# A change to a kernel

A Trainium2 kernel in raw Bass. Each change is traced through the code before it is run; then its result is given, and at the end why.

## The inputs

From the reference program:

~~~python
kernel_name = 'mk_adaln_d1_jaxref_r4_bde05e'
_drawn_inputs = setup_inputs
def setup_inputs(seed: int=0):
    np.random.seed(seed)
    _w = jnp.asarray
    def _L0_attn_setup():
        import jax, jax.numpy as jnp
        import numpy as np
        ROPE_THETA = 10000.0
        def _apply_rope(x, theta=ROPE_THETA):
            L, d_k = (x.shape[-2], x.shape[-1])
            inv_freq = 1.0 / theta ** (jnp.arange(0, d_k, 2, dtype=jnp.float32) / d_k)
            ang = jnp.arange(L, dtype=jnp.float32)[:, None] * inv_freq[None, :]
            ang = jnp.repeat(ang, 2, axis=-1)
            xr = x.reshape(x.shape[:-1] + (d_k // 2, 2))
            rot = jnp.stack((-xr[..., 1], xr[..., 0]), axis=-1).reshape(x.shape)
            return x * jnp.cos(ang) + rot * jnp.sin(ang)
        key = jax.random.key(seed)
        k1, k2, k3 = jax.random.split(key, 3)
        B, L, D = (2, 512, 512)
        std_qkv = np.sqrt(2.0 / (D + 3 * D)).astype(np.float32)
        std_o = np.sqrt(2.0 / (D + D)).astype(np.float32)
        return {'x': jax.random.normal(k1, (B, L, D), dtype=jnp.float32), 'W_qkv': jax.random.normal(k2, (3 * D, D), dtype=jnp.float32) * std_qkv, 'W_o': jax.random.normal(k3, (D, D), dtype=jnp.float32) * std_o}
    _L0_attn_in = _L0_attn_setup()
    def _L0_ffn_setup():
        import jax, jax.numpy as jnp
        import numpy as np
        TOP_K = 2
        key = jax.random.key(seed)
        k0, k1, k2, k3 = jax.random.split(key, 4)
        B, S, D, E, H = (4, 256, 512, 16, 256)
        x = jax.random.normal(k0, (B, S, D), jnp.float32) * 0.02
        Wg = jax.random.normal(k1, (E, D), jnp.float32) * 0.02
        balance_bias = jnp.zeros((E,), jnp.float32)
        W1 = jax.random.normal(k2, (E, D, H), jnp.float32) * 0.02
        W2 = jax.random.normal(k3, (E, H, D), jnp.float32) * 0.02
        return {'x': x, 'Wg': Wg, 'balance_bias': balance_bias, 'W1': W1, 'W2': W2}
    _L0_ffn_in = _L0_ffn_setup()
    _L0_c = _w((lambda *s: np.random.randn(*s).astype(np.float32) * 0.05)(4, 512))
    _L0_wmod = _w((lambda *s: np.random.randn(*s).astype(np.float32) * 0.05)(512, 6 * 512) * 512 ** (-0.5))
    _d = {'L0_attn_x': _L0_attn_in['x'], 'L0_attn_W_qkv': _L0_attn_in['W_qkv'], 'L0_attn_W_o': _L0_attn_in['W_o'], 'L0_ffn_Wg': _L0_ffn_in['Wg'], 'L0_ffn_balance_bias': _L0_ffn_in['balance_bias'], 'L0_ffn_W1': _L0_ffn_in['W1'], 'L0_ffn_W2': _L0_ffn_in['W2'], 'L0_c': _L0_c, 'L0_wmod': _L0_wmod}
    _x0 = _d['L0_attn_x']
    _d['L0_attn_x'] = jax.random.normal(jax.random.fold_in(jax.random.key(seed), 1), (4, 1024, 512), dtype=_x0.dtype)
    del _x0
    return _d
def setup_inputs(seed=0):
    import zlib
    import numpy as np
    out = dict(_drawn_inputs(seed))
    spreads = {'L0_ffn_balance_bias': (0.0, 0.8)}
    factors = {'L0_attn_W_qkv': 3.076,
     'L0_attn_W_o': 2.773,
     'L0_ffn_Wg': 4.448,
     'L0_ffn_W1': 4.239,
     'L0_ffn_W2': 4.152}
    for name, (base, spread) in spreads.items():
        noise = np.random.default_rng([zlib.crc32(name.encode()), seed]).standard_normal(out[name].shape)
        drawn = base * np.exp(spread * noise) if base else spread * noise
        out[name] = jnp.asarray(drawn.astype(out[name].dtype))
    for name, factor in factors.items():
        out[name] = (out[name] * factor).astype(out[name].dtype)
    return out
~~~

## The kernel

This version passes the check below. Parts that the changes do not touch are left out, as marked.

~~~python
import concourse.bass as bass
from concourse import mybir
from contextlib import ExitStack
B, L, D, H = 4, 1024, 512, 16
DH = D // H
E, F = 16, 256
P = 128
NT = L // P
TT = B * NT
C = D // P
HG = 4
G = H // HG
QC = 512
NQC = L // QC
EPS = 1e-5
SCALE = 1.0 / float(DH) ** 0.5
MROW = 3 * DH
# ... lines 18 to 33 stand in the diff
assert len(PAIRS) == STEPS and NM == 2 * STEPS
PROJECT = {project_step(i, t): (i, t) for i in range(GROUPS) for t in range(NT)}
TURN = {step + 2: it for step, it in PROJECT.items()}
# ... lines 37 to 53 stand in the diff
LOAD_MOD2 = {STEPS * (G * b + G - 1): b for b in range(B)}
LOAD_RES = {step - 2: bt for step, bt in SECOND.items()}
# ... lines 56 to 59 left out
    if step in SCORE:
        uses.append(("max", NM * SCORE[step][0] + SCORE[step][1]))
    for kind, table in (("norm", NORM_C), ("turn", TURN), ("max_turn", MAX_TURN), ("out", SECOND),
                        ("second_t", SECOND_T), ("logits", SECOND_L)):
        if step in table:
            major, minor = table[step]
            uses.append((kind, (2 if kind == "max_turn" else NT) * major + minor))
    if step in SCORE:
        uses.append(("max", NM * SCORE[step][0] + SCORE[step][1] + 1))
    if step in PROJECT:
        uses.append(("project", NT * PROJECT[step][0] + PROJECT[step][1]))
    return uses
RING = [use for step in TIMELINE for use in uses_of(step)]
PLACE = {use: k for k, use in enumerate(RING)}
BANK = {use: k % BANKS for k, use in enumerate(RING)}
# ... lines 75 to 77 left out
def adaln_block(nc, x, w_qkv_t, w_o_t, wg_t, bal, w1, w2, c_t, w_mod, ident, masks, rope, k_ones,
# ... lines 79 to 81 left out
    ALU, ACT, AX = mybir.AluOpType, mybir.ActivationFunctionType, mybir.AxisListType
# ... lines 83 to 89 left out
    with ctx:
        def sem(name):
            return ctx.enter_context(nc.semaphore(name))
# ... lines 93 to 96 left out
        def keep(name, shape, dt=f32):
            return ctx.enter_context(nc.sbuf_tensor(name, shape, dt))
        ident_f = keep("ident_f", [P, P])
        logits = keep("logits", [P, TT, E])
        with ExitStack() as part:
            def sb(name, shape, dt=f32):
                return part.enter_context(nc.sbuf_tensor(name, shape, dt))
            w_parts = sb("w_parts", [P, 2, 2, C, 384], f32r)
# ... lines 105 to 121 stand in the diff
            x_res = sb("x_res", [P, D])
            x_hat = sb("x_hat", [P, D])
# ... lines 124 to 130 stand in the diff
            mean_var = sb("mean_var", [P, 2, 2])
            rstd = sb("rstd", [P, 2, 2])
# ... lines 133 to 140 stand in the diff
            c_exp = sb("c_exp", [P, C, B])
# ... lines 142 to 157 stand in the diff
            raw_mod_in = [sem("raw_mod_in0"), sem("raw_mod_in1")]
            const_ready, w_lo_out, w_hi_out = sem("const_ready"), sem("w_lo_out"), sem("w_hi_out")
            silu_step, mod_ps, mod_step, mod_ready, mod_out = (
                sem("silu_step"), sem("mod_ps"), sem("mod_step"), sem("mod_ready"), sem("mod_out"))
            with nc.Block() as block:
# ... lines 163 to 169 stand in the diff
                    for k in range(6):
                        if k >= 2:
                            sp.wait_ge(mod_ps, k - 1)
                        sp.dma_start(raw_mod[k % 2], w_mod[:, :, k, :]).then_inc(raw_mod_in[k % 2], 16)
                    for k in range(6):
                        sp.wait_ge(mod_ready, k + 1)
                        sp.dma_start(mod_dram[k, :, :], mod_row[k]).then_inc(mod_out, 16)
# ... lines 177 to 183 stand in the diff
                            pool.wait_ge(w_split, 1)
                        pool.dma_start(raw_w, w_qkv_t[:, 2 * half:2 * half + 2, :]).then_inc(raw_w_in, 16)
                        pool.wait_ge(w_split_hi, half + 1)
                        nc.gpsimd.tensor_tensor(w_lo_stage[half], raw_w,
                                                w_hi_stage[:, 2 * half:2 * half + 2, :].bitcast(f32),
# ... lines 189 to 194 stand in the diff
                        act.wait_ge(raw_w_in, 16 * (half + 1))
                        nc.scalar.copy(w_hi_stage[:, 2 * half:2 * half + 2, :], raw_w).then_inc(w_split_hi, 1)
                    act.wait_ge(w_split, 2)
                    for half in range(2):
# ... lines 199 to 247 left out
                def _(pe):
                    pe.wait_ge(silu_step, 4)
                    for k in range(6):
# ... lines 251 to 253 left out
                        for c in range(C):
                            mm = nc.tensor.matmul(ring[0:B, k % 2, :], c_den[:, c, :], raw_mod[k % 2][:, c, :],
                                                  start=(c == 0), stop=(c == C - 1))
                        mm.then_inc(mod_ps, 1)
            mod1_in, mod2_in = sem("mod1_in"), sem("mod2_in")
            w_parts_in = [sem("w_parts_in0"), sem("w_parts_in1")]
            x_in_s = [sem("x_in0"), sem("x_in1")]
            stat_step, rstd_step, rstd_ready = sem("stat_step"), sem("rstd_step"), sem("rstd_ready")
            stat_ready, x_hat_ready, h_ready = sem("stat_ready"), sem("x_hat_ready"), sem("h_ready")
# ... lines 263 to 273 stand in the diff
            x_hat2, h2_ready = sem("x_hat2"), sem("h2_ready")
# ... lines 275 to 281 stand in the diff
                    def load_w(i):
                        if i == 0:
                            sp.wait_ge(w_lo_out, 16 * 2 * G)
                            sp.wait_ge(w_hi_out, 16 * G)
# ... lines 286 to 301 left out
                    def load_mod2(b):
                        if b:
                            sp.wait_ge(h2_ready, b * NT)
                        for k in (GA, SB, CB):
                            sp.dma_start(mod_b[:, k, :], mod_dram[k, b:b + 1, :].to_broadcast([P, D]))\
                                .then_inc(mod2_in, 16)
                    def load_residual(b, t):
                        u = b * NT + t
# ... lines 310 to 326 stand in the diff
                        if i >= 2:
                            sp.wait_ge(st_ps, STEPS * (i - 1))
                        sp.dma_start(stack_t[MROW:MROW + 2 * HG, i % 2, 0, :, half * QC:half * QC + QC].bitcast(f32),
                                     max_row[MROW:MROW + 2 * HG, :].bitcast(f32).unsqueeze(1).to_broadcast([2 * HG, HG, QC]))\
                            .then_inc(max_in, 16)
                    for step in TIMELINE:
# ... lines 333 to 337 left out
                            load_x(*LOAD_X[step])
                        if step in LOAD_W:
# ... lines 340 to 347 stand in the diff
                            b, t = SECOND_STAT[step]
                            sp.wait_ge(x1_ready, b * NT + t + 1)
# ... lines 350 to 357 left out
                def _(pe):
                    def bank_free(use):
# ... lines 360 to 362 left out
                        kind, u = RING[k]
# ... lines 364 to 402 left out
                    def turn(i, t):
# ... lines 404 to 406 left out
                        for s in range(2):
                            mm = nc.tensor.transpose(ring[:, BANK[use], s * P:s * P + P],
                                                     rope_a[:, t % 2, s * P:s * P + P], ident_f[:, :])
                        mm.then_inc(turn_ps, 1)
                    def score_rows(i, m):
                        h, qt, kc = MAXES[m]
                        use = ("max", NM * i + m)
                        width = min((qt + 1) * P - kc * 512, 512)
# ... lines 415 to 419 left out
                        mm = nc.tensor.matmul(ring[:, BANK[use], 0:width],
# ... lines 421 to 423 left out
                        if diagonal:
                            mm = nc.tensor.matmul(ring[:, BANK[use], width - P:width], ident_b[:, :],
                                                  masks_b[:, 0, :], start=False, stop=True)
# ... lines 427 to 433 stand in the diff
                                                     max_tok[:, t, :], ident_f[:, :])
# ... lines 435 to 441 stand in the diff
                            pe.wait_ge(max_in, 16 * (2 * i + qc + 1))
                        if step >= 2:
                            pe.wait_ge(exp_ready, step - 1)
                        for j in range(2):
                            h = 2 * hp + j
                            mm = nc.tensor.matmul(pair[:, step % 2, j, q0:QC],
# ... lines 448 to 450 left out
                            if diagonal:
                                mm = nc.tensor.matmul(pair[:, step % 2, j, q0:q0 + P], ident_b[:, :],
                                                      masks_b[:, 1, :], start=False, stop=True)
# ... lines 454 to 475 stand in the diff
                        pe.wait_ge(y_ready, 2 * (G * b + G - 1) + t // (NT // 2) + 1)
                        bank_free(use)
                        for g in range(G):
                            mm = nc.tensor.matmul(ring[:, BANK[use], :], y_t[:, g, t * P:t * P + P], w_out[:, g, :],
                                                  start=(g == 0), stop=(g == G - 1))
                        mm.then_inc(o_ps, 1)
                    def second_turn(b, t):
# ... lines 483 to 485 left out
                        for c in range(C):
                            mm = nc.tensor.transpose(ring[:, BANK[use], c * P:c * P + P],
                                                     h2[:, c * P:c * P + P], ident_f[:, :])
                        mm.then_inc(h2t_ps, 1)
                    def gate_logits(b, t):
# ... lines 491 to 493 left out
                        for c in range(C):
                            mm = nc.tensor.matmul(ring[:, BANK[use], 0:E], h2_t[:, c, :], w_gate[:, c, :],
                                                  start=(c == 0), stop=(c == C - 1))
                        mm.then_inc(logit_ps, 1)
                    for step in TIMELINE:
# ... lines 499 to 506 left out
                        if step in MAX_TURN:
                            turn_max(*MAX_TURN[step])
                        if step in SECOND:
                            out_projection(*SECOND[step])
                        if step in SECOND_T:
# ... lines 512 to 518 stand in the diff
                        if step in PROJECT:
                            project(*PROJECT[step])
# ... lines 521 to 533 stand in the diff
                        if b:
                            act.wait_ge(qkv_ps, NT * (G * b - 1) + t + 1)
                        nc.scalar.copy(h_hi[:, :, t * P:t * P + P],
                                       ring[:, BANK[use], :].rearrange("p (c n) -> p c n", c=C)).then_inc(ht_hi, 1)
                    def values_of(i, t):
# ... lines 539 to 555 stand in the diff
                        act.wait_ge(max_ps, 2 * i + half + 1)
                        if i or half:
# ... lines 558 to 574 stand in the diff
                        if b or t:
                            act.wait_ge(logit_ps, b * NT + t)
                        nc.scalar.copy(h2_t[:, :, :].rearrange("p c n -> p (c n)"), ring[:, BANK[use], :])\
                            .then_inc(h2t_ready, 1)
                    def take_logits(b, t):
                        use = ("logits", b * NT + t)
                        act.wait_ge(logit_ps, b * NT + t + 1)
                        nc.scalar.copy(logits[:, b * NT + t, :], ring[:, BANK[use], 0:E]).then_inc(logit_ready, 1)
                    act.wait_ge(w_lo_out, 16 * 2 * G)
# ... lines 584 to 589 stand in the diff
                            high_parts(*TURN[step])
                        if step in MAX_TURN:
                            rows_of_max(*MAX_TURN[step])
                        if step in SECOND_T:
                            second_turned(*SECOND_T[step])
                        if step in SECOND_L:
# ... lines 596 to 601 stand in the diff
                def _(dve):
                    def maximum(i, m):
# ... lines 604 to 630 stand in the diff
                            dve.wait_ge(rstd_ready, u - 1)
# ... lines 632 to 651 left out
                    def low_norm(b, t):
                        u = b * NT + t
                        use = ("norm", u)
                        cols = slice(t * P, t * P + P)
                        dve.wait_ge(ht_hi, u + 1)
                        nc.vector.tensor_tensor(h_lo[:, :, cols], ring[:, BANK[use], :].rearrange("p (c n) -> p c n", c=C),
# ... lines 658 to 669 stand in the diff
                        use = ("project", u)
                        dve.wait_ge(v_ready, u + 1)
                        if u >= 2:
# ... lines 673 to 695 stand in the diff
                        if t == 0:
# ... lines 697 to 711 left out
                    def second_normalise(b, t):
# ... lines 713 to 722 left out
                        nc.vector.scalar_tensor_tensor(out=h2[:, :], in0=h2[:, :],
                                                       scalar=rstd2[:, u % 2, 1:2], in1=mod_b[:, SB, :],
                                                       op0=ALU.mult, op1=ALU.add).then_inc(h2_ready, 1)
# ... lines 726 to 733 stand in the diff
                            normalise(*NORM_B[step])
                        if step in SECOND_STAT:
# ... lines 736 to 743 stand in the diff
                            low_parts(*TURN[step])
                        if step in SECOND:
                            gate_output(*SECOND[step])
                        if step in SCORE:
# ... lines 748 to 788 left out
        with ExitStack() as part:
            def sb(name, shape, dt=f32):
                return part.enter_context(nc.sbuf_tensor(name, shape, dt))
# ... lines 792 to 806 left out
            with ExitStack() as inner:
                def tmp(name, shape, dt=f32):
                    return inner.enter_context(nc.sbuf_tensor(name, shape, dt))
# ... lines 810 to 828 left out
                tiles = tmp("tiles", [P, E])
# ... lines 830 to 840 left out
                tok_ps = inner.enter_context(nc.psum_tensor("tok_ps", [P, SLOTS], f32))
# ... lines 842 to 972 left out
            with ExitStack() as inner:
                def ips(name, shape):
                    return inner.enter_context(nc.psum_tensor(name, shape, f32))
# ... lines 976 to 1153 left out
def _constants(np):
    ident = np.eye(P, dtype=np.float32)
    later = np.triu(np.ones((P, P), np.float32), 1) * np.float32(-1e30)
    masks = np.ascontiguousarray(np.stack([later, later.T], 1))
    inv = np.float32(1.0) / np.float32(10000.0) ** (np.arange(0, DH, 2, dtype=np.float32) / np.float32(DH))
# ... lines 1159 to 1165 stand in the diff
    rows = lambda n: np.ascontiguousarray(np.broadcast_to(np.arange(n, dtype=np.float32), (P, n)))
    tok_ids = np.ascontiguousarray(np.arange(TT * P, dtype=np.float32).reshape(TT, P).T)
    earlier = np.triu(np.ones((P, P), np.float32), 1)
    return dict(ident=ident, masks=masks, rope=rope, k_ones=k_ones, counts=rows(P),
# ... lines 1170 to 1195 left out
~~~

## The check

Each version is built for the chip and then run in the instruction-level simulator with its race detector on. The run must end, and the outputs must be finite and agree with the reference within bounds. A version can fail by a data race, a semaphore race, a deadlock, NaN or inf, wrong values, a read of memory that it has not written, or a refusal by the build. The simulator fills memory that was never written with NaN and refuses most reads of bytes that still belong to an earlier tile.

## Change 1, to the kernel above

~~~diff
--- before.py
+++ after.py
@@ -18,16 +18,17 @@
 STEPS = 24
 GROUPS = B * G
 BANKS = 3
+PROBS = 3
 PRIMED = 1
 def project_step(i, t):
-    return STEPS * (i - 1) + 3 * t - 7
+    return STEPS * (i - 1) + 3 * t - 13
 def norm_step(b, t):
     return project_step(G * b, t) - 4
 def second_step(b, t):
     last = STEPS * (G * b + G - 1)
     return last + 12 + 3 * t if t < NT // 2 else last + STEPS + 3 + 3 * (t - NT // 2)
-PAIRS = [(qc, hp, kt) for qc in range(NQC) for hp in range(2) for kt in range(4 * (qc + 1))]
-BLOCK_END = {n: 2 * qc + hp for n, (qc, hp, kt) in enumerate(PAIRS) if kt == 4 * qc + 3}
+PAIRS = [(qc, kt, hp) for qc in range(NQC) for kt in range(4 * (qc + 1)) for hp in range(2)]
+CHUNK_END = {n: qc for n, (qc, kt, hp) in enumerate(PAIRS) if kt == 4 * qc + 3 and hp}
 MAXES = [(h, qt, kc) for qt in range(NT) for h in range(HG) for kc in range(qt // 4 + 1)]
 NM = len(MAXES)
 HALF_MAXES = [sum(qt < 4 for h, qt, kc in MAXES), NM]
@@ -37,17 +38,20 @@
 NORM_A = {norm_step(b, t): (b, t) for b in range(B) for t in range(NT)}
 NORM_B = {step + 1: bt for step, bt in NORM_A.items()}
 NORM_C = {step + 2: bt for step, bt in NORM_A.items()}
-MAX_FROM = {i: STEPS * (i - 1) + 4 for i in range(GROUPS)}
+MAX_FROM = {i: STEPS * (i - 1) + 1 for i in range(GROUPS)}
 SCORE = {MAX_FROM[i] + m // 2: (i, m - m % 2) for i in range(GROUPS) for m in range(NM)}
 MAX_COMBINE = {MAX_FROM[i] + HALF_MAXES[half] // 2: (i, half) for i in range(GROUPS) for half in range(2)}
-MAX_TURN = {step + 1: ih for step, ih in MAX_COMBINE.items()}
-TAKE = {STEPS * i + n + 1: (i, k) for i in range(GROUPS) for n, k in BLOCK_END.items()}
-SCALE_Y = {step + 1: (i, k // 2) for step, (i, k) in TAKE.items() if k % 2}
+MAX_SUM = {step + 1: ih for step, ih in MAX_COMBINE.items()}
+MAX_PARTS = {step + 2: ih for step, ih in MAX_COMBINE.items()}
+MAX_TURN = {step + 3: ih for step, ih in MAX_COMBINE.items()}
+TAKE = {STEPS * i + n + 1: (i, qc) for i in range(GROUPS) for n, qc in CHUNK_END.items()}
 SECOND = {second_step(b, t): (b, t) for b in range(B) for t in range(NT)}
 SECOND_STAT = {step + 1: bt for step, bt in SECOND.items()}
 SECOND_H = {step + 2: bt for step, bt in SECOND.items()}
 SECOND_T = {step + 3: bt for step, bt in SECOND.items()}
 SECOND_L = {step + 4: bt for step, bt in SECOND.items()}
+STACK_OUT = {step: (i, t // 2) for step, (i, t) in TURN.items() if t % 2}
+STACK_IN = {step + 1: ij for step, ij in STACK_OUT.items()}
 LOAD_X = {step - 2: bt for step, bt in NORM_A.items()}
 LOAD_W = {project_step(i, 0) - (10 if i else 5): i for i in range(GROUPS)}
 LOAD_MOD1 = {norm_step(b, 0) - 4: b for b in range(B)}
@@ -105,17 +109,16 @@
             h_hi = sb("h_hi", [P, C, L], f32r)
             h_lo = sb("h_lo", [P, C, L], f32r)
             stack_t = sb("stack_t", [P, 2, 2, HG, L], f32r)
-            parts = sb("parts", [P, 2, 4, 2 * P], f32r)
+            parts = sb("parts", [P, 4, 2 * P], f32r)
             v_tok = sb("v_tok", [P, 2, NT, HG, DH])
-            probs = sb("probs", [P, 2, 2, QC])
+            probs = sb("probs", [P, PROBS, 2, QC])
             y_t = sb("y_t", [P, G, L])
             w_out = sb("w_out", [P, G, D])
             w_gate = sb("w_gate", [P, C, E])
-            trig = sb("trig", [P, 2, NT, DH])
+            trig = sb("trig", [P, 2, 2, NT, DH])
             masks_b = sb("masks_b", [P, 2, P], bf16)
             ident_b = sb("ident_b", [P, P], bf16)
             k_ones_sb = sb("k_ones_sb", [P, HG])
-            ones = sb("ones", [P, DH])
             neg_half = sb("neg_half", [P, 1])
             mod_b = sb("mod_b", [P, 5, D])
             x_in = sb("x_in", [P, 2, D])
@@ -124,7 +127,6 @@
             x1 = sb("x1", [P, D])
             h2 = sb("h2", [P, D])
             h2_t = sb("h2_t", [P, C, P])
-            r_den = sb("r_den", [P, QC])
             rope_a = sb("rope_a", [P, 2, 2 * P])
             rope_b = sb("rope_b", [P, 2 * P])
             stats = sb("stats", [P, 2, 6])
@@ -133,8 +135,11 @@
             stats2 = sb("stats2", [P, 2, 6])
             mean_var2 = sb("mean_var2", [P, 2, 2])
             rstd2 = sb("rstd2", [P, 2, 2])
-            neg_max = sb("neg_max", [P, NT, HG])
-            neg_max2 = sb("neg_max2", [P, NT // 2, HG])
+            neg_max = sb("neg_max", [P, 3, NT // 2, HG])
+            row_den = sb("row_den", [P, 3, NT // 2, HG])
+            den_at = sb("den_at", [P, 2, NT // 2, HG])
+            neg_all = sb("neg_all", [P, NT // 2, HG])
+            log_den = sb("log_den", [P, NT // 2, HG])
             max_tok = sb("max_tok", [P, NT // 2, MROW + 2 * HG])
             max_row = sb("max_row", [P, QC], f32r)
             c_sb = sb("c_sb", [P, C, B])
@@ -142,16 +147,16 @@
             c_den = sb("c_den", [P, C, B])
             ring = part.enter_context(nc.psum_tensor("ring", [P, BANKS, 512], f32))
             pair = part.enter_context(nc.psum_tensor("pair", [P, 2, 2, 512], f32))
-            yd_ps = part.enter_context(nc.psum_tensor("yd_ps", [P, QC], f32))
+            y_ps = part.enter_context(nc.psum_tensor("y_ps", [P, QC], f32))
             raw_w = y_t[:, :, :].rearrange("p g l -> p (g l)")[:, 0:2 * 1536].rearrange("p (c n) -> p c n", c=2)
             w_hi_stage = w_parts[:, :, :, :, :].rearrange("p a k c n -> p (a k c n)")\
                 .rearrange("p (c n) -> p c n", c=C)
             w_lo_stage = [buf[:, :, :].rearrange("p c l -> p (c l)")[:, 0:2 * 1536].rearrange("p (c n) -> p c n", c=2)
                           for buf in (h_hi, h_lo)]
-            raw_mod = [probs[:, :, :, :].rearrange("p a b q -> p (a b) q"),
+            raw_mod = [probs[:, 0:2, :, :].rearrange("p a b q -> p (a b) q"),
                        mod_b[:, 0:4, :]]
             mod_row = [x_in[0:B, 0, :], x_in[0:B, 1, :], x_res[0:B, :], x_hat[0:B, :], x1[0:B, :], h2[0:B, :]]
-            mod_sign, mod_size = r_den[0:B, :], h2_t[0:B, :, :].rearrange("p c n -> p (c n)")
+            mod_sign, mod_size = max_row[0:B, :].bitcast(f32), h2_t[0:B, :, :].rearrange("p c n -> p (c n)")
             masks_f = rope_a[:, 0, :].rearrange("p (k n) -> p k n", k=2)
             const_in = sem("const_in")
             raw_w_in, w_split_hi, w_split = sem("raw_w_in"), sem("w_split_hi"), sem("w_split")
@@ -163,7 +168,7 @@
                 @block.sync
                 def _(sp):
                     for k, (dst, src) in enumerate([(ident_f[:, :], ident), (masks_f[:, :, :], masks),
-                                                    (trig[:, :, :, :], rope), (k_ones_sb[:, :], k_ones),
+                                                    (trig[:, :, :, :, :], rope), (k_ones_sb[:, :], k_ones),
                                                     (w_out[:, :, :], w_o_t), (w_gate[:, :, :], wg_t),
                                                     (c_sb[:, :, :], c_t)]):
                         sp.dma_start(dst, src).then_inc(const_in, 16)
@@ -177,7 +182,6 @@
                     sp.wait_ge(mod_out, 96)
                 @block.gpsimd
                 def _(pool):
-                    nc.gpsimd.memset(ones[:, :], 1.0).then_inc(const_ready, 1)
                     nc.gpsimd.memset(neg_half[:, :], -0.5).then_inc(const_ready, 1)
                     for half in range(2):
                         if half:
@@ -189,6 +193,7 @@
                                                 ALU.subtract).then_inc(w_split, 1)
                 @block.scalar
                 def _(act):
+                    nc.scalar.preload_act_table_set("natural_log_exp_and_others")
                     act.wait_ge(const_in, 112)
                     nc.scalar.activation(c_exp[:, :, :], c_sb[:, :, :], ACT.Exp, scale=-1.0).then_inc(silu_step, 1)
                     for half in range(2):
@@ -263,11 +268,13 @@
             ht_ps, ht_hi, ht_lo = sem("ht_ps"), sem("ht_hi"), sem("ht_lo")
             qkv_ps, rope_terms, v_ready, roped = sem("qkv_ps"), sem("rope_terms"), sem("v_ready"), sem("roped")
             turn_ps, parts_hi, parts_lo = sem("turn_ps"), sem("parts_hi"), sem("parts_lo")
-            stack_in = [sem("stack_in0"), sem("stack_in1")]
-            s_ps, s_read, max_step, max_ps, max_rows, max_in = (
-                sem("s_ps"), sem("s_read"), sem("max_step"), sem("max_ps"), sem("max_rows"), sem("max_in"))
-            st_ps, exp_ready, pv_done, yd_taken, r_ready, y_ready = (
-                sem("st_ps"), sem("exp_ready"), sem("pv_done"), sem("yd_taken"), sem("r_ready"), sem("y_ready"))
+            stack_out, stack_in = sem("stack_out"), [sem("stack_in0"), sem("stack_in1")]
+            s_ps, s_max, s_read, max_ps, max_rows, max_in = (
+                sem("s_ps"), sem("s_max"), sem("s_read"), sem("max_ps"), sem("max_rows"), sem("max_in"))
+            neg_ready, den_exp, den_scaled, den_ready, log_ready, parts_of_max = (
+                sem("neg_ready"), sem("den_exp"), sem("den_scaled"), sem("den_ready"), sem("log_ready"), sem("parts_of_max"))
+            neg_all_ready, shift_ready = sem("neg_all_ready"), sem("shift_ready")
+            st_ps, exp_ready, pv_done, y_ready = sem("st_ps"), sem("exp_ready"), sem("pv_done"), sem("y_ready")
             o_ps, o_gated, x1_ready, res_in = sem("o_ps"), sem("o_gated"), sem("x1_ready"), sem("res_in")
             stat2_step, stat2_ready, rstd2_step, rstd2_ready = (
                 sem("stat2_step"), sem("stat2_ready"), sem("rstd2_step"), sem("rstd2_ready"))
@@ -275,7 +282,8 @@
             h2t_ps, h2t_ready, logit_ps, logit_ready = (
                 sem("h2t_ps"), sem("h2t_ready"), sem("logit_ps"), sem("logit_ready"))
             x1_out, h2_out = sem("x1_out"), sem("h2_out")
-            PIECES = 3 * HG
+            PIECES = 6
+            stack_dram = nc.dram_tensor("stack_dram", [GROUPS * G, P, 4, 2 * P], f32, kind="Internal").ap()
             with nc.Block() as block:
                 @block.sync
                 def _(sp):
@@ -310,17 +318,20 @@
                         if u:
                             sp.wait_ge(x1_ready, u)
                         sp.dma_start(x_res[:, :], x_tiles[u, :, :]).then_inc(res_in, 16)
+                    def parts_to_dram(i, j):
+                        sp.wait_ge(parts_lo, NT * i + 2 * j + 2)
+                        sp.dma_start(stack_dram[G * i + j, :, :, :], parts[:, :, :].bitcast(f32)).then_inc(stack_out, 16)
                     def stack_parts(i, j):
-                        sp.wait_ge(parts_lo, NT * i + 2 * j + 2)
+                        sp.wait_ge(stack_out, 16 * (G * i + j + 1))
                         if i >= 2:
-                            last = STEPS * (i - 2) + (18 + 2 * j if j < 2 else STEPS)
-                            sp.wait_ge(st_ps, last)
+                            sp.wait_ge(st_ps, STEPS * (i - 2) + (12 + 4 * j if j < 2 else STEPS))
+                        if G * i + j >= 2:
+                            sp.wait_ge(stack_in[j % 2], 16 * PIECES * (2 * i + j // 2))
                         cols = slice(2 * P * j, 2 * P * j + 2 * P)
-                        for h in range(HG):
-                            rows = slice(DH * h, DH * h + DH)
-                            for k, pieces in enumerate((slice(0, 4, 2), slice(1, 3), slice(0, 4, 3))):
-                                sp.dma_start(stack_t[DH * k:DH * k + DH, i % 2, :, h, cols].bitcast(f32),
-                                             parts[rows, j % 2, pieces, :].bitcast(f32))\
+                        for k, pieces in enumerate(((0, 2), (1, 2), (0, 3))):
+                            for s, piece in enumerate(pieces):
+                                sp.dma_start(stack_t[DH * k:DH * k + DH, i % 2, s, :, cols].bitcast(f32),
+                                             stack_dram[G * i + j, :, piece, :].rearrange("(h d) n -> d h n", d=DH))\
                                     .then_inc(stack_in[j % 2], 16)
                     def stack_max(i, half):
                         sp.wait_ge(max_rows, 2 * i + half + 1)
@@ -340,8 +351,10 @@
                             load_w(LOAD_W[step])
                         if step in LOAD_RES:
                             load_residual(*LOAD_RES[step])
-                        if step in TURN and TURN[step][1] % 2:
-                            stack_parts(TURN[step][0], TURN[step][1] // 2)
+                        if step in STACK_OUT:
+                            parts_to_dram(*STACK_OUT[step])
+                        if step in STACK_IN:
+                            stack_parts(*STACK_IN[step])
                         if step in MAX_TURN:
                             stack_max(*MAX_TURN[step])
                         if step in SECOND_STAT:
@@ -427,7 +440,7 @@
                         mm.then_inc(s_ps, 1)
                     def turn_max(i, half):
                         use = ("max_turn", 2 * i + half)
-                        pe.wait_ge(max_step, 3 * (2 * i + half + 1))
+                        pe.wait_ge(parts_of_max, 2 * (2 * i + half + 1))
                         bank_free(use)
                         for t in range(NT // 2):
                             mm = nc.tensor.transpose(ring[0:MROW + 2 * HG, BANK[use], t * P:t * P + P],
@@ -435,7 +448,7 @@
                         mm.then_inc(max_ps, 1)
                     def score_columns(step):
                         i, n = divmod(step, STEPS)
-                        qc, hp, kt = PAIRS[n]
+                        qc, kt, hp = PAIRS[n]
                         q0 = max(0, kt * P - qc * QC)
                         diagonal = kt * P >= qc * QC
                         if kt == 0 and hp == 0:
@@ -454,22 +467,18 @@
                         mm.then_inc(st_ps, 1)
                     def values(step):
                         i, n = divmod(step, STEPS)
-                        qc, hp, kt = PAIRS[n]
+                        qc, kt, hp = PAIRS[n]
                         q0 = max(0, kt * P - qc * QC)
                         first, last = kt == 0, kt == 4 * qc + 3
-                        if n == 0:
+                        if n == 1:
                             pe.wait_ge(v_ready, NT * (i + 1))
                         pe.wait_ge(exp_ready, step + 1)
-                        if first and (i or n):
-                            pe.wait_ge(yd_taken, 2 * (4 * i + 2 * qc + hp))
-                        for j in range(2):
-                            at = 64 * hp + 32 * j
-                            nc.tensor.matmul(yd_ps[at:at + 32, q0:QC], v_tok[:, i % 2, kt, 2 * hp + j, :],
-                                             probs[:, step % 2, j, q0:QC], start=first, stop=last)
-                        for j in range(2):
-                            at = 64 - 64 * hp + 32 * j
-                            mm = nc.tensor.matmul(yd_ps[at:at + 32, q0:QC], ones[:, :],
-                                                  probs[:, step % 2, j, q0:QC], start=first, stop=last)
+                        if first and (i or qc):
+                            pe.wait_ge(y_ready, 2 * i + qc)
+                        for h in range(HG):
+                            mm = nc.tensor.matmul(y_ps[DH * h:DH * h + DH, q0:QC], v_tok[:, i % 2, kt, h, :],
+                                                  probs[:, (step - 1 + h // 2) % PROBS, h % 2, q0:QC],
+                                                  start=first, stop=last)
                         mm.then_inc(pv_done, 1)
                     def out_projection(b, t):
                         use = ("out", b * NT + t)
@@ -512,7 +521,7 @@
                             second_turn(*SECOND_T[step])
                         if step in SECOND_L:
                             gate_logits(*SECOND_L[step])
-                        if 0 <= step - 1 < STEPS * GROUPS:
+                        if 0 <= step - 1 < STEPS * GROUPS and step % 2 == 0:
                             values(step - 1)
                         if step in SCORE:
                             score_rows(SCORE[step][0], SCORE[step][1] + 1)
@@ -521,13 +530,37 @@
                 @block.scalar
                 def _(act):
                     def exponentials(step):
-                        qc, hp, kt = PAIRS[step % STEPS]
+                        qc, kt, hp = PAIRS[step % STEPS]
                         q0 = max(0, kt * P - qc * QC)
                         act.wait_ge(st_ps, step + 1)
-                        if step >= 2:
-                            act.wait_ge(pv_done, step - 1)
-                        nc.scalar.activation(probs[:, step % 2, :, q0:QC], pair[:, step % 2, :, q0:QC], ACT.Exp,
-                                             scale=SCALE).then_inc(exp_ready, 1)
+                        if step >= PROBS:
+                            act.wait_ge(pv_done, (step - PROBS) // 2 + 1)
+                        nc.scalar.activation(probs[:, step % PROBS, :, q0:QC], pair[:, step % 2, :, q0:QC], ACT.Exp)\
+                            .then_inc(exp_ready, 1)
+                    def row_sums(i, m):
+                        h, qt, kc = MAXES[m]
+                        use = ("max", NM * i + m)
+                        width = min((qt + 1) * P - kc * 512, 512)
+                        which, t = (0, qt) if qt < 4 else (1 + kc, qt - 4)
+                        act.wait_ge(s_max, NM * i + m + 1)
+                        if m == 0 and i:
+                            act.wait_ge(den_ready, 2 * i)
+                        row = ring[:, BANK[use], 0:width]
+                        nc.scalar.activation(row, row, ACT.Exp, bias=neg_max[:, which, t, h:h + 1],
+                                             accum_out=row_den[:, which, t, h:h + 1]).then_inc(s_read, 1)
+                    def scale_chunks(i):
+                        act.wait_ge(neg_ready, i + 1)
+                        nc.scalar.activation(den_at[:, :, :, :], den_at[:, :, :, :], ACT.Exp).then_inc(den_exp, 1)
+                    def log_sums(i, half):
+                        if half:
+                            act.wait_ge(den_ready, 2 * i + 2)
+                            sums = den_at[:, 0, :, :]
+                        else:
+                            act.wait_ge(s_read, NM * i + HALF_MAXES[0])
+                            sums = row_den[:, 0, :, :]
+                        if i or half:
+                            act.wait_ge(parts_of_max, 2 * (2 * i + half))
+                        nc.scalar.activation(log_den[:, :, :], sums, ACT.Ln).then_inc(log_ready, 1)
                     def first_norm(b, t):
                         use = ("norm", b * NT + t)
                         act.wait_ge(ht_ps, b * NT + t + 1)
@@ -539,17 +572,17 @@
                         use = ("project", NT * i + t)
                         act.wait_ge(qkv_ps, NT * i + t + 1)
                         if i >= 2:
-                            act.wait_ge(pv_done, STEPS * (i - 2) + 16 + t + 1)
+                            act.wait_ge(pv_done, STEPS // 2 * (i - 2) + NT // 2 + t + 1)
                         nc.scalar.copy(v_tok[:, i % 2, t, :, :].rearrange("p h d -> p (h d)"),
                                        ring[:, BANK[use], 256:384]).then_inc(v_ready, 1)
                     def high_parts(i, t):
                         use = ("turn", NT * i + t)
                         j = G * i + t // 2
                         act.wait_ge(turn_ps, NT * i + t + 1)
-                        if j >= 2:
-                            act.wait_ge(stack_in[j % 2], 16 * PIECES * (j // 2))
+                        if j:
+                            act.wait_ge(stack_out, 16 * j)
                         cols = slice(t % 2 * P, t % 2 * P + P)
-                        nc.scalar.copy(parts[:, j % 2, 0:4:2, cols],
+                        nc.scalar.copy(parts[:, 0:4:2, cols],
                                        ring[:, BANK[use], 0:2 * P].rearrange("p (s n) -> p s n", s=2)).then_inc(parts_hi, 1)
                     def rows_of_max(i, half):
                         use = ("max_turn", 2 * i + half)
@@ -558,17 +591,11 @@
                             act.wait_ge(max_in, 16 * (2 * i + half))
                         nc.scalar.copy(max_row[MROW:MROW + 2 * HG, :], ring[MROW:MROW + 2 * HG, BANK[use], :])\
                             .then_inc(max_rows, 1)
-                    def take_output(i, k):
-                        qc, hp = divmod(k, 2)
-                        at = 64 * hp
-                        act.wait_ge(pv_done, STEPS * i + [n for n in BLOCK_END if BLOCK_END[n] == k][0] + 1)
+                    def take_output(i, qc):
+                        act.wait_ge(pv_done, STEPS // 2 * i + (NT // 2 if qc == 0 else STEPS // 2))
                         if i >= G:
                             act.wait_ge(o_ps, (i // G - 1) * NT + (qc + 1) * (NT // 2))
-                        if (i or qc) and hp == 0:
-                            act.wait_ge(y_ready, 2 * i + qc)
-                        nc.scalar.copy(r_den[at:at + 64, :], yd_ps[64 - at:128 - at, :]).then_inc(yd_taken, 1)
-                        nc.scalar.copy(y_t[at:at + 64, i % G, qc * QC:qc * QC + QC], yd_ps[at:at + 64, :])\
-                            .then_inc(yd_taken, 1)
+                        nc.scalar.copy(y_t[:, i % G, qc * QC:qc * QC + QC], y_ps[:, :]).then_inc(y_ready, 1)
                     def second_turned(b, t):
                         use = ("second_t", b * NT + t)
                         act.wait_ge(h2t_ps, b * NT + t + 1)
@@ -584,6 +611,8 @@
                     for step in TIMELINE:
                         if 0 <= step < STEPS * GROUPS:
                             exponentials(step)
+                        if step in SCORE:
+                            row_sums(SCORE[step][0], SCORE[step][1])
                         if step in NORM_C:
                             first_norm(*NORM_C[step])
                         if step in TURN:
@@ -596,6 +625,12 @@
                             take_logits(*SECOND_L[step])
                         if step in TAKE:
                             take_output(*TAKE[step])
+                        if step in MAX_COMBINE and MAX_COMBINE[step][1]:
+                            scale_chunks(MAX_COMBINE[step][0])
+                        if step in MAX_SUM:
+                            log_sums(*MAX_SUM[step])
+                        if step in SCORE:
+                            row_sums(SCORE[step][0], SCORE[step][1] + 1)
                         if step in PROJECT:
                             values_of(*PROJECT[step])
                 @block.vector
@@ -604,27 +639,43 @@
                         h, qt, kc = MAXES[m]
                         use = ("max", NM * i + m)
                         width = min((qt + 1) * P - kc * 512, 512)
-                        dst = neg_max2[:, qt - 4, h:h + 1] if kc else neg_max[:, qt, h:h + 1]
+                        which, t = (0, qt) if qt < 4 else (1 + kc, qt - 4)
                         dve.wait_ge(s_ps, NM * i + m + 1)
-                        nc.vector.tensor_reduce(dst, ring[:, BANK[use], 0:width], AX.X, ALU.max, negate=True)\
-                            .then_inc(s_read, 1)
-                    def max_to_parts(i, half):
+                        if m == 0 and i:
+                            dve.wait_ge(s_read, NM * i)
+                        nc.vector.tensor_reduce(neg_max[:, which, t, h:h + 1], ring[:, BANK[use], 0:width], AX.X, ALU.max,
+                                                negate=True).then_inc(s_max, 1)
+                    def chunks_of_rows(i):
+                        dve.wait_ge(s_max, NM * i + NM)
+                        if i:
+                            dve.wait_ge(parts_of_max, 4 * i)
+                            dve.wait_ge(log_ready, 2 * i)
+                        nc.vector.tensor_tensor(neg_all[:, :, :], neg_max[:, 1, :, :], neg_max[:, 2, :, :], ALU.min)\
+                            .then_inc(neg_all_ready, 1)
+                        dve.wait_ge(neg_all_ready, i + 1)
+                        nc.vector.tensor_tensor(den_at[:, :, :, :], neg_all[:, :, :].unsqueeze(1).to_broadcast([P, 2, NT // 2, HG]),
+                                                neg_max[:, 1:3, :, :], ALU.subtract).then_inc(neg_ready, 1)
+                    def sum_of_chunks(i):
+                        dve.wait_ge(den_exp, i + 1)
+                        dve.wait_ge(s_read, NM * i + NM)
+                        nc.vector.tensor_tensor(den_at[:, :, :, :], den_at[:, :, :, :], row_den[:, 1:3, :, :], ALU.mult)\
+                            .then_inc(den_scaled, 1)
+                        dve.wait_ge(den_scaled, i + 1)
+                        nc.vector.tensor_tensor(den_at[:, 0, :, :], den_at[:, 0, :, :], den_at[:, 1, :, :], ALU.add)\
+                            .then_inc(den_ready, 2)
+                    def parts_of_shift(i, half):
                         u = 2 * i + half
-                        tiles = slice(half * (NT // 2), half * (NT // 2) + NT // 2)
-                        dve.wait_ge(s_read, NM * i + HALF_MAXES[half])
-                        if half:
-                            nc.vector.tensor_tensor(neg_max[:, tiles, :], neg_max[:, tiles, :], neg_max2[:, :, :], ALU.min)\
-                                .then_inc(max_step, 1)
-                        else:
-                            dve.sem_inc(max_step, 1)
-                        dve.wait_ge(max_step, 3 * u + 1)
+                        neg = neg_all[:, :, :] if half else neg_max[:, 0, :, :]
+                        dve.wait_ge(log_ready, u + 1)
+                        nc.vector.tensor_tensor(log_den[:, :, :], neg, log_den[:, :, :], ALU.subtract).then_inc(shift_ready, 1)
+                        dve.wait_ge(shift_ready, u + 1)
                         if u:
                             dve.wait_ge(max_ps, u)
-                        nc.vector.tensor_copy(max_tok[:, :, MROW:MROW + 2 * HG:2].bitcast(f32r), neg_max[:, tiles, :])\
-                            .then_inc(max_step, 1)
-                        dve.wait_ge(max_step, 3 * u + 2)
-                        nc.vector.tensor_tensor(max_tok[:, :, MROW + 1:MROW + 2 * HG:2], neg_max[:, tiles, :],
-                                                max_tok[:, :, MROW:MROW + 2 * HG:2], ALU.subtract).then_inc(max_step, 1)
+                        nc.vector.tensor_copy(max_tok[:, :, MROW:MROW + 2 * HG:2].bitcast(f32r), log_den[:, :, :])\
+                            .then_inc(parts_of_max, 1)
+                        dve.wait_ge(parts_of_max, 2 * u + 1)
+                        nc.vector.tensor_tensor(max_tok[:, :, MROW + 1:MROW + 2 * HG:2], log_den[:, :, :],
+                                                max_tok[:, :, MROW:MROW + 2 * HG:2], ALU.subtract).then_inc(parts_of_max, 1)
                     def statistics(b, t):
                         u = b * NT + t
                         if u >= 2:
@@ -658,12 +709,11 @@
                                                 h_hi[:, :, cols].bitcast(f32), ALU.subtract).then_inc(ht_lo, 1)
                     def low_parts(i, t):
                         use = ("turn", NT * i + t)
-                        j = G * i + t // 2
                         cols = slice(t % 2 * P, t % 2 * P + P)
                         dve.wait_ge(parts_hi, NT * i + t + 1)
-                        nc.vector.tensor_tensor(parts[:, j % 2, 1:4:2, cols],
+                        nc.vector.tensor_tensor(parts[:, 1:4:2, cols],
                                                 ring[:, BANK[use], 0:2 * P].rearrange("p (s n) -> p s n", s=2),
-                                                parts[:, j % 2, 0:4:2, cols].bitcast(f32), ALU.subtract)\
+                                                parts[:, 0:4:2, cols].bitcast(f32), ALU.subtract)\
                             .then_inc(parts_lo, 1)
                     def rope(i, t):
                         u = NT * i + t
@@ -673,23 +723,17 @@
                             dve.wait_ge(turn_ps, u - 1)
                         if u:
                             dve.wait_ge(roped, u)
-                        qk = ring[:, BANK[use], 0:256].rearrange("p (h d) -> p h d", d=DH)
-                        nc.vector.tensor_tensor(rope_a[:, t % 2, :].rearrange("p (h d) -> p h d", d=DH), qk,
-                                                trig[:, 0, t, :].unsqueeze(1).to_broadcast([P, 2 * HG, DH]),
+                        qk = ring[:, BANK[use], 0:256].rearrange("p (s h d) -> p s h d", s=2, d=DH)
+                        nc.vector.tensor_tensor(rope_a[:, t % 2, :].rearrange("p (s h d) -> p s h d", s=2, d=DH), qk,
+                                                trig[:, 0, :, t, :].unsqueeze(2).to_broadcast([P, 2, HG, DH]),
                                                 ALU.mult).then_inc(rope_terms, 1)
                         for half in range(2):
                             lo, src = 16 * half, 16 * (1 - half)
                             nc.vector.tensor_tensor(
-                                rope_b[:, :].rearrange("p (h d) -> p h d", d=DH)[:, :, lo:lo + 16],
-                                qk[:, :, src:src + 16],
-                                trig[:, 1, t, lo:lo + 16].unsqueeze(1).to_broadcast([P, 2 * HG, 16]),
+                                rope_b[:, :].rearrange("p (s h d) -> p s h d", s=2, d=DH)[:, :, :, lo:lo + 16],
+                                qk[:, :, :, src:src + 16],
+                                trig[:, 1, :, t, lo:lo + 16].unsqueeze(2).to_broadcast([P, 2, HG, 16]),
                                 ALU.mult).then_inc(rope_terms, 1)
-                    def scale_output(i, qc):
-                        part_of_y = y_t[:, i % G, qc * QC:(qc + 1) * QC]
-                        dve.wait_ge(yd_taken, 8 * i + 4 * qc + 4)
-                        nc.vector.reciprocal(r_den[:, :], r_den[:, :]).then_inc(r_ready, 1)
-                        dve.wait_ge(r_ready, 2 * i + qc + 1)
-                        nc.vector.tensor_tensor(part_of_y, part_of_y, r_den[:, :], ALU.mult).then_inc(y_ready, 1)
                     def gate_output(b, t):
                         u = b * NT + t
                         use = ("out", u)
@@ -726,8 +770,12 @@
                     for step in TIMELINE:
                         if step in SCORE:
                             maximum(SCORE[step][0], SCORE[step][1])
-                        if step in MAX_COMBINE:
-                            max_to_parts(*MAX_COMBINE[step])
+                        if step in MAX_COMBINE and MAX_COMBINE[step][1]:
+                            chunks_of_rows(MAX_COMBINE[step][0])
+                        if step in MAX_SUM and MAX_SUM[step][1]:
+                            sum_of_chunks(MAX_SUM[step][0])
+                        if step in MAX_PARTS:
+                            parts_of_shift(*MAX_PARTS[step])
                         if step in NORM_A:
                             statistics(*NORM_A[step])
                         if step in NORM_B:
@@ -736,8 +784,6 @@
                             second_statistics(*SECOND_STAT[step])
                         if step in SECOND_H:
                             second_normalise(*SECOND_H[step])
-                        if step in SCALE_Y:
-                            scale_output(*SCALE_Y[step])
                         if step in NORM_C:
                             low_norm(*NORM_C[step])
                         if step in TURN:
@@ -1159,7 +1205,8 @@
     angle = np.arange(L, dtype=np.float32)[:, None] * inv[None, :]
     cos, sin = np.cos(angle), np.sin(angle)
     rope = np.stack([np.concatenate([cos, cos], 1), np.concatenate([-sin, sin], 1)])
-    rope = np.ascontiguousarray(rope.reshape(2, NT, P, DH).transpose(2, 0, 1, 3).astype(np.float32))
+    rope = rope.astype(np.float32).reshape(2, 1, NT, P, DH) * np.array([SCALE, 1.0], np.float32).reshape(1, 2, 1, 1, 1)
+    rope = np.ascontiguousarray(rope.transpose(3, 0, 1, 2, 4))
     k_ones = np.zeros((P, HG), np.float32)
     for h in range(HG):
         k_ones[MROW + 2 * h:MROW + 2 * h + 2, h] = 1.0
~~~

### Trace

1. Hunks in order.
   - Tables: `PROBS = 3`; `project_step` moves from -7 to -13; `PAIRS` becomes (qc, kt, hp); `CHUNK_END` is new; `MAX_FROM` moves from +4 to +1; `MAX_SUM`, `MAX_PARTS`, `STACK_OUT` and `STACK_IN` are new, and `MAX_TURN` moves to +3.
   - Buffers: `parts` is halved, `probs` has three slots, and `trig` is doubled. `ones` and `r_den` are gone. `neg_max` is reshaped; `row_den`, `den_at`, `neg_all` and `log_den` are new. `yd_ps` becomes `y_ps`.
   - Setup: `raw_mod` and `mod_sign` move, one `const_ready` increment goes, and a table preload is added.
   - Semaphores: a new set, and `PIECES = 6`.
   - SP: `stack_dram` bounce. PE: `turn_max` wait, and `values` on even steps.
   - ACT: `row_sums`, `scale_chunks`, `log_sums`, `take_output`. DVE: `maximum`, `chunks_of_rows`, `sum_of_chunks`, `parts_of_shift`, `rope`; `scale_output` is removed.
   - Constants: `rope` gains SCALE for q.

2. Tables by hand. qc=0 has 4·2 = 8 pairs (n 0..7) and qc=1 has 16 (n 8..23), 24 in all. `NM` = 16 + 32 = 48, so `HALF_MAXES = [16, 48]`. `SCORE` covers steps 24(i-1)+1 to 24i for group i. `MAX_COMBINE` falls at 24(i-1)+9 for half 0 and at 24i+1 for half 1. `CHUNK_END` is {7: 0, 23: 1}, so `TAKE` is at 24i+8 and 24i+24. No key within these tables collides. `TIMELINE` is left out.

3. Is the three-slot `probs` safe? Exp of step 5 overwrites step 2's slot and waits `pv_done` ≥ (5-3)//2+1 = 2. That is `values(3)`, which reads slots (3-1)%3 = 2 and 0, the slots of steps 2 and 3. Step 3 waits for 1, given by `values(1)` at PE step 2. The last step, 383, waits for 191, which `values(381)` gives. This holds.

4. Does `y_ps` accumulate and turn over correctly? Each h writes partitions 32h..32h+31, its own quadrant, and kt=0 starts with q0=0 over all 512 columns. The Trainium skill's PSUM page makes the zero region bank × quadrant, so the four groups do not clear each other. The next chunk waits `y_ready` ≥ 2i+qc, incremented by the ACT copy. That copy waits `pv_done` 12i+4 or 12i+12, matching 4 and 8 products. Closed.

5. Is `stack_t` overwritten too early? For j=0, `STEPS * (i - 2) + 12` covers n ≤ 11, the last use of kt 0 and 1; j=1 gives 16, for kt 2 and 3. The `stack_in` wait, 96·(2i + j//2), equals all earlier increments on that parity, so no two batches share the count in flight. Pieces (0,2), (1,2), (0,3) equal the old slices. `stack_dram` index G·i+j reaches 63 of 64. `high_parts` waits `stack_out` 16·j before reusing the single `parts`. Closed.

6. Is `v_tok` reused safely? `values_of(i, t)` waits 12(i-2)+5+t; kt=t in qc=1 is product 4+t, so the count is exact. For t=0 the PE issues it at step 24(i-2)+10 and ACT asks at 24(i-2)+11. Reachable.

7. Do `trig` and the `rope` APs fit? The constant has shape (2,2,NT,P,DH), transposed to [P,2,2,NT,DH], as `trig` expects. The operands have three free dims; the h dim of `trig` is a broadcast. SCALE lands on s=0, q, and Exp drops its scale. Consistent. In SBUF, `parts` gives back 4096 B and `probs` takes 4096; `trig` +2048 meets `r_den` -2048; the small tiles net a few hundred bytes.

8. Does the new softmax chain make progress across groups? ACT's printed order within a step is `exponentials`, then `row_sums(SCORE[step][0], SCORE[step][1])`, later `scale_chunks`, `log_sums`, and the second `row_sums`.
   For group 0, `row_sums(0, 0)` skips the wait because i=0. Group 0's sums run over steps -23 to 0. `log_sums(0, 0)` at step -13 waits `s_read` ≥ 16; those sums belong to steps -23 to -16, earlier on the same queue. Half 0 therefore progresses.

9. At step 1, `SCORE[1]` is (1, 0), because `MAX_FROM[1]` = 1, and `MAX_COMBINE[1]` is (0, 1), because -23 + 24 = 1. Both hit the same step.
   ACT reaches `row_sums(1, 0)` first. It contains `if m == 0 and i: act.wait_ge(den_ready, 2 * i)`, so it waits for `den_ready` ≥ 2.
   The only increment is in `sum_of_chunks`, `.then_inc(den_ready, 2)`; the value 2 needs `sum_of_chunks(0)`, on DVE at step 2.
   That function begins `dve.wait_ge(den_exp, i + 1)`, so it needs `den_exp` ≥ 1.
   The only increment of `den_exp` is in `scale_chunks(0)`, an ACT instruction at step 1, printed after the waiting `row_sums(1, 0)`.

10. Could ACT pass the wait another way? Could ACT run `scale_chunks` ahead? The Trainium skill's TensorE page gives ScalarE a strict FIFO and reordering to PE only; a wait at the queue head holds everything behind it. Could `den_ready` reach 2 otherwise? It starts at zero and has no other increment in the printed lines. `scale_chunks` sits behind `if step in MAX_COMBINE and MAX_COMBINE[step][1]`, true at step 1 with i=0, not earlier. The cycle is ACT `row_sums(1, 0)` → DVE `sum_of_chunks(0)` → ACT `scale_chunks(0)` → ACT queue order. It does not depend on timing.

11. Does DVE get that far? At step 1 `maximum(1, 0)` waits `s_read` ≥ 48, which group 0's sums give; `chunks_of_rows(0)` has its 48 `s_max` and proceeds; DVE then stops at `sum_of_chunks(0)`. PE stalls later for `exp_ready`. `neg_max[:, 1:3]` is not yet rewritten, as group 1 begins with which=0, so no race comes first.

12. Remaining places. `const_ready` loses one increment; no printed line waits for it. `row_sums` writes fp32 in place in PSUM after `s_max`, legal for ScalarE. `log_sums` waits `parts_of_max` 2u before rewriting `log_den`, matching two increments per half.

13. Weighing: the buffer reuse examined is ordered, and no earlier race or uninitialised read was found. The circular wait at step 1 is certain on every schedule and precedes any output. The forecast is that the run stops with ACT at `den_ready` and DVE at `den_exp`.

Verdict before the run: it deadlocks (chance of passing: 3 in 100).

### Result

The version deadlocked.

~~~text
DeadlockException: Deadlock detected!
simulate(): machine quiescent with 26 timeline(s) still parked — deadlock:
  core 0 I-13663: parked on SemWait { wait: SyncWait { sync_type: semaphore, id: 135, ant_name: Some("parts_hi"), wait_mode: sem_ge_imm, wait_value: Some(13), wait_reg: None }, receive_overhead_ns: 7 }
  core 0 I-17397: parked on SemWait { wait: SyncWait { sync_type: semaphore, id: 131, ant_name: Some("rope_terms"), wait_mode: sem_ge_imm, wait_value: Some(42), wait_reg: None }, receive_overhead_ns: 35 }
[cut]
~~~

## Trying a fix

Step 9 found the circular wait. The cut message shows it at step 1: `parts_hi` ≥ 13 is DVE's `low_parts(1, 4)`, fed by `high_parts(1, 4)` behind ACT's blocked `row_sums(1, 0)`. The `rope_terms` wait is likely a follower. `den_ready` need only guard rows 1:3, from m = 16.

~~~diff
--- before.py
+++ after.py
@@ -544,5 +544,5 @@
                         which, t = (0, qt) if qt < 4 else (1 + kc, qt - 4)
                         act.wait_ge(s_max, NM * i + m + 1)
-                        if m == 0 and i:
+                        if m == HALF_MAXES[0] and i:
                             act.wait_ge(den_ready, 2 * i)
                         row = ring[:, BANK[use], 0:width]
~~~

The first 16 sums write `row_den[:, 0]`, whose reader `log_sums(i - 1, 0)` is ordered before them through `log_ready`, DVE and `s_max`. The wait moves to step 24(i-1)+9, after `sum_of_chunks(i - 1)` at 24(i-1)+2, so ACT can issue `scale_chunks`. No count or space changes. The later groups have not run yet, so a hidden race, another wait in left-out lines or a numeric error remains possible; the printed counts examined close. Chance of passing: 82 in 100.

The patched version passed the check.

The run confirms that the moved wait ends the deadlock and that all groups then pass; the patched version was not run on a chip. The patch cures the fault and keeps the change whole. It adds no order, since `log_sums(i - 1, 1)` on ACT already waits for the same `den_ready` count at step 24(i-1)+2. Reading `rope_terms` as a follower was a guess at left-out lines.

## Why change 1 failed

In a strict FIFO, as the TensorE page of the Trainium skill describes ScalarE's queue, a wait must not depend on an instruction that stands later in the same queue. Before the change no such loop existed: the denominators came from matmuls with `ones` into `yd_ps`, and ACT had no `row_sums`. A chip would hang too, because the in-order queue and the waits suffice.

The trace in hindsight. Steps 9 and 10 decided it, and they hold. Step 8 is false in "`log_sums(0, 0)` at step -13": `MAX_COMBINE` for (0, 0) is at -15, so `MAX_SUM` is at -14; its conclusion stands. Step 11 is false in "DVE then stops at `sum_of_chunks(0)`", and step 13 repeats it with "DVE at `den_exp`": DVE stops one step earlier, in `low_parts(1, 4)`. Step 11 is also unsupported in "PE stalls later for `exp_ready`": `exp_ready` lacks nothing that PE needs before step 4, while at step 2 the use ("max", 50) falls on the bank of ("max", 48), which the blocked `row_sums(1, 0)` still has to read. PE therefore most likely stops in `bank_free`, but the waits of `bank_free` are left out and the message is cut. Whether anything waits for `const_ready` (step 12) rested on left-out lines; the patched version passed with the increment gone. The trace named no second fault, and the run of the patched version showed none.

To carry over. When a change adds a wait or reorders the work around one, as in overlapping one group's first work with the last work of the group before, follow that wait to its increment and check that nothing on that path stands later in the waiting engine's own queue.
